# Evacuation of the pairwise-product PSUM banks split between ScalarE and VectorE by step, with the start-up clearing and PE warm-up targets rearranged to match

A Trainium2 kernel in raw Bass, reviewed for correctness before it was run.

## The reference

~~~python
import numpy as np
import jax
import jax.numpy as jnp
def _softmax(x, axis=-1):
    return jax.nn.softmax(x, axis=axis)
def _gelu(x):
    return jax.nn.gelu(x, approximate=True)
def _silu(x):
    return jax.nn.silu(x)
def _sigmoid(x):
    return jax.nn.sigmoid(x)
def _layernorm(x, axis=-1, eps=1e-05):
    m = jnp.mean(x, axis=axis, keepdims=True)
    v = jnp.var(x, axis=axis, keepdims=True)
    return (x - m) / jnp.sqrt(v + eps)
def _scatter_add(tgt, idx, src, axis=0):
    return tgt.at[idx].add(src)
def _segment_sum(src, seg, n):
    return jax.ops.segment_sum(src, seg, n)
kernel_name = 'mk_dlrm_tower_d1_rec_r8_ae7144'
def setup_inputs(seed: int=0):
    np.random.seed(seed)
    _w = jnp.asarray
    def _rec_inputs():
        import jax
        import jax.numpy as jnp
        _tk = jax.random.key(seed)
        ids = jnp.stack([jax.random.randint(jax.random.fold_in(_tk, 200 + f), (2048,), 0, v, jnp.int32) for f, v in enumerate([1250, 1250, 1000, 125000, 12500, 1000, 1250, 1250, 12500, 1250, 1000, 1250, 1000, 1000, 1000, 1000, 1250, 1250, 12500, 1000, 1250, 12500, 1250, 1000, 12500, 1000])], axis=1)
        tbl_0 = 0.05 * jax.random.normal(jax.random.fold_in(_tk, 500 + 0), (1250, 128), jnp.float32)
        tbl_1 = 0.05 * jax.random.normal(jax.random.fold_in(_tk, 500 + 1), (1250, 128), jnp.float32)
        tbl_2 = 0.05 * jax.random.normal(jax.random.fold_in(_tk, 500 + 2), (1000, 128), jnp.float32)
        tbl_3 = 0.05 * jax.random.normal(jax.random.fold_in(_tk, 500 + 3), (125000, 128), jnp.float32)
        tbl_4 = 0.05 * jax.random.normal(jax.random.fold_in(_tk, 500 + 4), (12500, 128), jnp.float32)
        tbl_5 = 0.05 * jax.random.normal(jax.random.fold_in(_tk, 500 + 5), (1000, 128), jnp.float32)
        tbl_6 = 0.05 * jax.random.normal(jax.random.fold_in(_tk, 500 + 6), (1250, 128), jnp.float32)
        tbl_7 = 0.05 * jax.random.normal(jax.random.fold_in(_tk, 500 + 7), (1250, 128), jnp.float32)
        tbl_8 = 0.05 * jax.random.normal(jax.random.fold_in(_tk, 500 + 8), (12500, 128), jnp.float32)
        tbl_9 = 0.05 * jax.random.normal(jax.random.fold_in(_tk, 500 + 9), (1250, 128), jnp.float32)
        tbl_10 = 0.05 * jax.random.normal(jax.random.fold_in(_tk, 500 + 10), (1000, 128), jnp.float32)
        tbl_11 = 0.05 * jax.random.normal(jax.random.fold_in(_tk, 500 + 11), (1250, 128), jnp.float32)
        tbl_12 = 0.05 * jax.random.normal(jax.random.fold_in(_tk, 500 + 12), (1000, 128), jnp.float32)
        tbl_13 = 0.05 * jax.random.normal(jax.random.fold_in(_tk, 500 + 13), (1000, 128), jnp.float32)
        tbl_14 = 0.05 * jax.random.normal(jax.random.fold_in(_tk, 500 + 14), (1000, 128), jnp.float32)
        tbl_15 = 0.05 * jax.random.normal(jax.random.fold_in(_tk, 500 + 15), (1000, 128), jnp.float32)
        tbl_16 = 0.05 * jax.random.normal(jax.random.fold_in(_tk, 500 + 16), (1250, 128), jnp.float32)
        tbl_17 = 0.05 * jax.random.normal(jax.random.fold_in(_tk, 500 + 17), (1250, 128), jnp.float32)
        tbl_18 = 0.05 * jax.random.normal(jax.random.fold_in(_tk, 500 + 18), (12500, 128), jnp.float32)
        tbl_19 = 0.05 * jax.random.normal(jax.random.fold_in(_tk, 500 + 19), (1000, 128), jnp.float32)
        tbl_20 = 0.05 * jax.random.normal(jax.random.fold_in(_tk, 500 + 20), (1250, 128), jnp.float32)
        tbl_21 = 0.05 * jax.random.normal(jax.random.fold_in(_tk, 500 + 21), (12500, 128), jnp.float32)
        tbl_22 = 0.05 * jax.random.normal(jax.random.fold_in(_tk, 500 + 22), (1250, 128), jnp.float32)
        tbl_23 = 0.05 * jax.random.normal(jax.random.fold_in(_tk, 500 + 23), (1000, 128), jnp.float32)
        tbl_24 = 0.05 * jax.random.normal(jax.random.fold_in(_tk, 500 + 24), (12500, 128), jnp.float32)
        tbl_25 = 0.05 * jax.random.normal(jax.random.fold_in(_tk, 500 + 25), (1000, 128), jnp.float32)
        _rk = jax.random.fold_in(_tk, 7)
        r_dense_features = -0.000292821 + 1.00034 * jax.random.normal(jax.random.fold_in(_rk, 101), (2048, 128), jnp.float32)
        W_top1 = 0.0405887 * jax.random.normal(jax.random.fold_in(_tk, 801), (607, 512), jnp.float32)
        W_top2 = 0.0441942 * jax.random.normal(jax.random.fold_in(_tk, 802), (512, 256), jnp.float32)
        W_top3 = 0.0625 * jax.random.normal(jax.random.fold_in(_tk, 803), (256, 1), jnp.float32)
        b_top1 = jnp.zeros((512,), jnp.float32)
        b_top2 = jnp.zeros((256,), jnp.float32)
        return (r_dense_features, ids, tbl_0, tbl_1, tbl_2, tbl_3, tbl_4, tbl_5, tbl_6, tbl_7, tbl_8, tbl_9, tbl_10, tbl_11, tbl_12, tbl_13, tbl_14, tbl_15, tbl_16, tbl_17, tbl_18, tbl_19, tbl_20, tbl_21, tbl_22, tbl_23, tbl_24, tbl_25, W_top1, b_top1, W_top2, b_top2, W_top3)
    r_dense_features, ids, tbl_0, tbl_1, tbl_2, tbl_3, tbl_4, tbl_5, tbl_6, tbl_7, tbl_8, tbl_9, tbl_10, tbl_11, tbl_12, tbl_13, tbl_14, tbl_15, tbl_16, tbl_17, tbl_18, tbl_19, tbl_20, tbl_21, tbl_22, tbl_23, tbl_24, tbl_25, W_top1, b_top1, W_top2, b_top2, W_top3 = _rec_inputs()
    def _L0_rec_setup():
        import jax, jax.numpy as jnp
        import numpy as np
        F = 26
        _TRIU_I, _TRIU_J = np.triu_indices(F + 1, k=1)
        key = jax.random.key(seed)
        k1, k2 = jax.random.split(key)
        B, D = (4096, 128)
        dense_features = jax.random.normal(k1, (B, D), dtype=jnp.float32)
        sparse_features = jax.random.normal(k2, (B, F, D), dtype=jnp.float32)
        return {'dense_features': dense_features, 'sparse_features': sparse_features}
    _L0_rec_all = _L0_rec_setup()
    _L0_rec_in = {k: v for k, v in _L0_rec_all.items() if k in ()}
    del _L0_rec_all
    return {'r_dense_features': r_dense_features, 'ids': ids, 'tbl_0': tbl_0, 'tbl_1': tbl_1, 'tbl_2': tbl_2, 'tbl_3': tbl_3, 'tbl_4': tbl_4, 'tbl_5': tbl_5, 'tbl_6': tbl_6, 'tbl_7': tbl_7, 'tbl_8': tbl_8, 'tbl_9': tbl_9, 'tbl_10': tbl_10, 'tbl_11': tbl_11, 'tbl_12': tbl_12, 'tbl_13': tbl_13, 'tbl_14': tbl_14, 'tbl_15': tbl_15, 'tbl_16': tbl_16, 'tbl_17': tbl_17, 'tbl_18': tbl_18, 'tbl_19': tbl_19, 'tbl_20': tbl_20, 'tbl_21': tbl_21, 'tbl_22': tbl_22, 'tbl_23': tbl_23, 'tbl_24': tbl_24, 'tbl_25': tbl_25, 'W_top1': W_top1, 'b_top1': b_top1, 'W_top2': W_top2, 'b_top2': b_top2, 'W_top3': W_top3}
def reference(r_dense_features, ids, tbl_0, tbl_1, tbl_2, tbl_3, tbl_4, tbl_5, tbl_6, tbl_7, tbl_8, tbl_9, tbl_10, tbl_11, tbl_12, tbl_13, tbl_14, tbl_15, tbl_16, tbl_17, tbl_18, tbl_19, tbl_20, tbl_21, tbl_22, tbl_23, tbl_24, tbl_25, W_top1, b_top1, W_top2, b_top2, W_top3):
    import jax
    import jax.numpy as jnp
    def _L0_rec_ref(dense_features, sparse_features):
        import jax, jax.numpy as jnp
        import numpy as np
        F = 26
        _TRIU_I, _TRIU_J = np.triu_indices(F + 1, k=1)
        combined = jnp.concatenate([dense_features[:, None, :], sparse_features], axis=1)
        interactions = jnp.einsum('bfd,bgd->bfg', combined, combined)
        interactions_flat = interactions[:, _TRIU_I, _TRIU_J]
        return jnp.concatenate([dense_features, interactions_flat], axis=1)
    e = jnp.stack([tbl_0[ids[:, 0]], tbl_1[ids[:, 1]], tbl_2[ids[:, 2]], tbl_3[ids[:, 3]], tbl_4[ids[:, 4]], tbl_5[ids[:, 5]], tbl_6[ids[:, 6]], tbl_7[ids[:, 7]], tbl_8[ids[:, 8]], tbl_9[ids[:, 9]], tbl_10[ids[:, 10]], tbl_11[ids[:, 11]], tbl_12[ids[:, 12]], tbl_13[ids[:, 13]], tbl_14[ids[:, 14]], tbl_15[ids[:, 15]], tbl_16[ids[:, 16]], tbl_17[ids[:, 17]], tbl_18[ids[:, 18]], tbl_19[ids[:, 19]], tbl_20[ids[:, 20]], tbl_21[ids[:, 21]], tbl_22[ids[:, 22]], tbl_23[ids[:, 23]], tbl_24[ids[:, 24]], tbl_25[ids[:, 25]]], axis=1)
    z = _L0_rec_ref(r_dense_features, e)
    z = z.reshape(z.shape[0], -1)
    h = jnp.concatenate([z, r_dense_features], axis=1)
    h = jnp.maximum(h @ W_top1 + b_top1, 0.0)
    h = jnp.maximum(h @ W_top2 + b_top2, 0.0)
    y = h @ W_top3
    return y
_drawn_inputs = setup_inputs
def setup_inputs(seed=0):
    import zlib
    import numpy as np
    out = dict(_drawn_inputs(seed))
    spreads = {'b_top1': (0.0, 0.1), 'b_top2': (0.0, 0.1)}
    factors = {}
    for name, (base, spread) in spreads.items():
        noise = np.random.default_rng([zlib.crc32(name.encode()), seed]).standard_normal(out[name].shape)
        drawn = base * np.exp(spread * noise) if base else spread * noise
        out[name] = jnp.asarray(drawn.astype(out[name].dtype))
    for name, factor in factors.items():
        out[name] = (out[name] * factor).astype(out[name].dtype)
    return out
~~~

## The kernel before

This version passed the check below.

~~~python
from contextlib import ExitStack
import concourse.bass as bass
from concourse import mybir
F32 = mybir.dt.float32
F32R = mybir.dt.float32r
I32 = mybir.dt.int32
U32 = mybir.dt.uint32
ALU = mybir.AluOpType
ACT = mybir.ActivationFunctionType
P = 128
LOOKUP_TABLES = [2, 5, 10, 12, 13, 14, 15, 19, 23, 25]
ROWS = 45
GROUP = 8
def build(nc, aps, out):
    ids = aps["ids"]
    B, NTAB = ids.shape
    D = aps["r_dense_features"].shape[1]
    assert D == P
    F = NTAB + 1
    NA = F - 1
    H1 = aps["W_top1"].shape[1]
    H2 = aps["W_top2"].shape[1]
    PAIRS = F * (F - 1) // 2
    TILE = P
    T = 2
    BS = T * TILE
    NB = B // BS
    NTILE = B // TILE
    NL = len(LOOKUP_TABLES)
    GATHER_TABLES = [f for f in range(NTAB) if f not in LOOKUP_TABLES]
    NG = len(GATHER_TABLES)
    VP = 125
    KT = aps[f"tbl_{LOOKUP_TABLES[0]}"].shape[0] // VP
    assert all(aps[f"tbl_{f}"].shape[0] == VP * KT for f in LOOKUP_TABLES)
    VP16 = VP // 16 * 16
    CH = 2
    SLOTS = 3
    KC = KT // CH
    QUAD = 4
    QW = 32
    NI = BS // QUAD
    STEPS = 4
    GROUPS_STEP = NI // STEPS
    K_PAIR = [(k, min(P, PAIRS - k)) for k in range(0, PAIRS, P)]
    KX = len(K_PAIR)
    NU = 4
    COUPLES_OF = [range(NA // 2 * b // NU, NA // 2 * (b + 1) // NU) for b in range(NU)]
    assert max(len(c) for c in COUPLES_OF) <= 4
    PAIR0 = [F * a - a * (a + 1) // 2 for a in range(F)]
    XGROUPS = [list(range(g, min(g + 4, NG + 1))) for g in range(0, NG + 1, 4)]
    NX = len(XGROUPS)
    RING = 4
    IDS_SLOTS = 3
    WARM_UP = 16
    assert (NL, NX, H1 // P, H2 // P, NG % GROUP) == (10, 5, 4, 2, 0)
    def stages():
        def lookups(n, *tables):
            for m in tables:
                if n < NB:
                    yield "lookup", n, m, 0
        def rows(n, t, *groups):
            for g in groups:
                if n < NB:
                    yield "rows", n, t, g
        def layer(stage, n, *blocks):
            for b in blocks:
                if n >= 0:
                    yield stage, n, b, 0
        yield from lookups(0, *range(NL - 2))
        yield from rows(0, 0, 0, 1)
        yield from lookups(0, NL - 2)
        yield from rows(0, 0, 2, 3, 4)
        yield from lookups(0, NL - 1)
        for n in range(NB):
            yield "products", n, 0, 0
            yield from lookups(n + 1, 0)
            yield from layer("layer1", n - 1, 0)
            yield from lookups(n + 1, 1)
            yield from layer("layer1", n - 1, 1)
            yield from lookups(n + 1, 2)
            yield "products", n, 1, 0
            if n == 0:
                yield from lookups(n + 1, 3)
            yield from rows(n, 1, 0, 1)
            yield from layer("layer1", n - 1, 2)
            if n > 0:
                yield from lookups(n + 1, 3)
            yield from rows(n, 1, 2, 3)
            yield from layer("layer1", n - 1, 3)
            yield from rows(n, 1, 4)
            yield from lookups(n + 1, 4)
            if n == NB - 1:
                yield from layer("layer2", n - 1, 0)
            yield "products", n, 2, 0
            yield from lookups(n + 1, 5)
            if n < NB - 1:
                yield from layer("layer2", n - 1, 0)
            yield from lookups(n + 1, 6)
            yield from layer("layer2", n - 1, 1)
            yield from lookups(n + 1, 7)
            if n < NB - 1:
                yield from layer("layer3", n - 1, 0)
            yield "products", n, 3, 0
            if n == NB - 1:
                yield from layer("layer3", n - 1, 0)
            yield from lookups(n + 1, 8)
            yield from layer("unblock", n, 0, 1)
            yield from rows(n + 1, 0, 0, 1)
            yield from layer("unblock", n, 2, 3)
            yield from rows(n + 1, 0, 2, 3, 4)
            yield from lookups(n + 1, 9)
            yield from layer("pairs", n, 0, 1, 2)
        yield from layer("layer1", NB - 1, 0, 1, 2, 3)
        yield from layer("layer2", NB - 1, 0, 1)
        yield from layer("layer3", NB - 1, 0)
    RING_STAGES = ("rows", "lookup", "unblock", "pairs", "layer1", "layer2", "layer3")
    USE = {}
    for stage in stages():
        if stage[0] in RING_STAGES:
            USE[stage] = len(USE)
    def filled(*stage):
        return USE[stage] + 1
    def emptied(*stage):
        return USE[stage] % RING, USE[stage] // RING + 1
    def rows_on_vector(t, g):
        return g == 1 or (t, g) == (1, 3)
    def unblock_on_vector(b):
        return b % 2 == 1
    FROM_RAW = [0, 2, 4, 6]
    LO_ON_VECTOR = [m for m in range(NL) if m not in FROM_RAW] + FROM_RAW[:2]
    LO_ON_GPSIMD = FROM_RAW[2:]
    FIRST_GROUPS_BEHIND = {1: 0, 2: 3, 3: 6, 4: 9}
    with ExitStack() as ctx:
        def sb(name, shape, dt=F32):
            return ctx.enter_context(nc.sbuf_tensor(name, shape, dt))
        def sem(name):
            return ctx.enter_context(nc.semaphore(name))
        ident = sb("ident", [P, P])
        ids_all = sb("ids_all", [P, NTILE, NTAB], I32)
        ids_spread = sb("ids_spread", [P, IDS_SLOTS, BS], I32)
        vrow_i = sb("vrow_i", [VP, KT], I32)
        vrow = sb("vrow", [VP, KT])
        table_hi = sb("table_hi", [VP, NL, KT, D], F32R)
        table_lo = sb("table_lo", [VP, NL, KT, D], F32R)
        onehot = sb("onehot", [VP, SLOTS, KC, BS], F32R)
        rows = sb("rows", [P, ROWS, D])
        dense = sb("dense", [P, 2, D])
        XT = sb("xt", [D, 2, BS, F])
        A = sb("A", [P, NA, NI])
        pairs_and_more = sb("pairs_and_more", [NI + 1, QUAD, PAIRS])
        x_dense = sb("x_dense", [P, 2, BS])
        x = sb("x", [P, KX, BS])
        h1 = sb("h1", [P, H1 // P, BS])
        w1 = sb("w1", [P, 1 + KX, H1])
        w2 = sb("w2", [P, H1 // P, H2])
        w3 = sb("w3", [P, H2 // P])
        b1 = sb("b1", [P, H1 // P])
        b2 = sb("b2", [P, H2 // P])
        h2 = x[:, 0:H2 // P, :]
        pairs = pairs_and_more[0:NI]
        beside_pairs = pairs_and_more[NI:].rearrange("p j x -> p (j x)")
        y_row = beside_pairs[:, 0:BS]
        IDS_ROWS = BS // D
        IDS0 = ROWS - NL * IDS_ROWS
        def ids_place(u):
            if u < NL:
                place = rows[:, IDS0 + IDS_ROWS * u:IDS0 + IDS_ROWS * (u + 1), :]
                return place.rearrange("p k d -> p (k d)").bitcast(I32)
            return ids_spread[:, (u - NL) % IDS_SLOTS, :]
        W = KT * D
        h1_flat, w1_flat, w2_flat = (t[:].rearrange("p k s -> p (k s)") for t in (h1, w1, w2))
        late_xt = XT[:, 1].rearrange("p s f -> p (s f)")
        raw_place = dict(zip(FROM_RAW, [h1_flat[:, 0:W], w1_flat[:, 0:W], w1_flat[:, W:2 * W], w2_flat[:, 0:W]]))
        for i, m in enumerate(m for m in range(NL) if m not in FROM_RAW):
            raw_place[m] = late_xt[:, i * W:(i + 1) * W]
        raw = [raw_place[m][0:VP].rearrange("p (k d) -> p k d", k=KT) for m in range(NL)]
        w1_again = w2_flat[:, 0:H1]
        ring = ctx.enter_context(nc.psum_tensor("ring", [P, RING, 512], F32))
        idb = ctx.enter_context(nc.psum_tensor("idb", [P, 2, 512], F32))
        gram = ctx.enter_context(nc.psum_tensor("gram", [P, 2, 512], F32))
        ids_landed = sem("ids_landed")
        first_ids_landed = [sem(f"first_ids_landed{m}") for m in range(NL)]
        ids_spread_landed = [sem(f"ids_spread_landed{q}") for q in range(IDS_SLOTS)]
        idb_ready = sem("idb_ready")
        rows_landed = [[sem(f"rows_landed{q}_{u}") for u in range(NG // GROUP)] for q in range(3)]
        dense_landed = [sem(f"dense_landed{q}") for q in range(2)]
        raw_landed = [sem(f"raw_landed{m}") for m in range(NL)]
        w1_landed = sem("w1_landed")
        weights_landed = sem("weights_landed")
        const_ready = sem("const_ready")
        vrow_ready = sem("vrow_ready")
        pads_cleared = sem("pads_cleared")
        hi_ready = sem("hi_ready")
        lo_by_vector = sem("lo_by_vector")
        lo_by_gpsimd = sem("lo_by_gpsimd")
        w1_ready = sem("w1_ready")
        onehot_ready = sem("onehot_ready")
        chunk_used = sem("chunk_used")
        ring_filled = sem("ring_filled")
        ring_emptied = [sem(f"ring_emptied{q}") for q in range(RING)]
        gram_ready = sem("gram_ready")
        gram_act = sem("gram_act")
        gram_dve = sem("gram_dve")
        y_stored = sem("y_stored")
        block = ctx.enter_context(nc.Block())
        def lo_ready(m):
            if m in LO_ON_GPSIMD:
                return lo_by_gpsimd, LO_ON_GPSIMD.index(m) + 1
            return lo_by_vector, LO_ON_VECTOR.index(m) + 1
        def product_views(n, s, j):
            dst = A[QW * j:QW * j + F, :, s * GROUPS_STEP:(s + 1) * GROUPS_STEP].rearrange("b a g -> b g a")
            src = gram[QW * j:QW * j + F, s % 2, 0:GROUPS_STEP * NA].rearrange("b (g a) -> b g a", a=NA)
            return dst, src
        def unblocked_views(b, ps):
            for i, u in enumerate(COUPLES_OF[b]):
                for a, p0 in ((2 * u, 0), (2 * u + 1, NI)):
                    blk = ps[p0:p0 + NI, i * P:(i + 1) * P].rearrange("p (j b) -> p j b", j=QUAD)
                    yield pairs[:, :, PAIR0[a]:PAIR0[a] + NA - a], blk[:, :, a + 1:F]
        def rows_view(n, t, g):
            f0, f1 = XGROUPS[g][0], XGROUPS[g][-1] + 1
            return XT[:, n % 2, t * TILE:(t + 1) * TILE, f0:f1].rearrange("d s f -> d f s")
        @block.sync
        def _(sp):
            def spread_ids(u):
                if u >= NL + IDS_SLOTS:
                    sp.wait_ge(idb_ready, u - IDS_SLOTS + 1)
                n, m = divmod(u, NL)
                f = LOOKUP_TABLES[m]
                src = aps["ids_t"][f:f + 1, n * BS:(n + 1) * BS].to_broadcast([P, BS])
                sp.dma_start(ids_place(u), src).then_inc(
                    first_ids_landed[u] if u < NL else ids_spread_landed[(u - NL) % IDS_SLOTS], 16)
            def load_raw(m):
                src = aps[f"tbl_{LOOKUP_TABLES[m]}"].rearrange("(p k) d -> p k d", k=KT)
                for part in (slice(0, VP16), slice(VP16, VP)):
                    sp.dma_start(raw[m][part], src[part]).then_inc(raw_landed[m], 16)
            def load_dense(k):
                if k >= 2:
                    sp.wait_ge(ring_filled, filled("rows", (k - 2) // T, (k - 2) % T, 0))
                sp.dma_start(dense[:, k % 2], aps["r_dense_features"][k * TILE:(k + 1) * TILE, :]).then_inc(
                    dense_landed[k % 2], 16)
            sp.dma_start(ids_all[:], ids.rearrange("(t p) f -> p t f", p=P)).then_inc(ids_landed, 16)
            for m in range(NL):
                spread_ids(m)
                load_raw(m)
            load_dense(0)
            load_dense(1)
            for u in range(NL, NL + IDS_SLOTS):
                spread_ids(u)
            W1, W2 = aps["W_top1"], aps["W_top2"]
            def load_weights():
                for m in FROM_RAW[1:]:
                    sp.wait_ge(*lo_ready(m))
                sp.dma_start(w1[:, 0], W1[0:D, :]).then_inc(w1_landed, 16)
                sp.dma_start(w1_again, W1[D + PAIRS:2 * D + PAIRS, :]).then_inc(w1_landed, 16)
                for k, (k0, w) in enumerate(K_PAIR):
                    sp.dma_start(w1[0:w, 1 + k], W1[D + k0:D + k0 + w, :]).then_inc(weights_landed, 16)
                with nc.allow_non_contiguous_dma(reason="biases and W3: a few hundred single values, once"):
                    sp.dma_start(w3[:], aps["W_top3"].rearrange("(k p) o -> p (k o)", p=P)).then_inc(weights_landed, 16)
                    sp.dma_start(b1[:], aps["b_top1"].rearrange("(n p) -> p n", p=P)).then_inc(weights_landed, 16)
                    sp.dma_start(b2[:], aps["b_top2"].rearrange("(n p) -> p n", p=P)).then_inc(weights_landed, 16)
            def load_w2():
                sp.wait_ge(w1_ready, 1)
                sp.dma_start(w2[:], W2.rearrange("(k p) n -> p k n", p=P)).then_inc(weights_landed, 16)
            for stage, n, a, b in stages():
                u = n * NL + a + 2 + IDS_SLOTS
                if stage == "lookup" and NL + IDS_SLOTS <= u < NB * NL:
                    spread_ids(u)
                if stage == "rows" and b == 0 and n * T + a + 2 < NTILE:
                    load_dense(n * T + a + 2)
                if (stage, n, a) == ("lookup", 1, 3):
                    load_weights()
                if (stage, n, a) == ("lookup", 1, 7):
                    load_w2()
        @block.gpsimd
        def _(pool):
            def lower_part(m):
                pool.wait_ge(hi_ready, m + 1)
                pool.tensor_tensor(table_lo[:, m], raw[m], table_hi[:, m].bitcast(F32), ALU.subtract).then_inc(
                    lo_by_gpsimd, 1)
            def wait_for_turn(group):
                if group in FIRST_GROUPS_BEHIND:
                    pool.wait_ge(ring_filled, filled("lookup", 0, FIRST_GROUPS_BEHIND[group], 0))
                elif group > 0:
                    pool.wait_ge(gram_ready, group - 4)
            def gathers(k):
                for g, f in enumerate(GATHER_TABLES):
                    i = k * NG + g
                    if g % GROUP == 0:
                        wait_for_turn(i // GROUP)
                    u, first = divmod(i - IDS0, IDS_ROWS)
                    if 0 <= u < NL and first == 0:
                        pool.wait_ge(idb_ready, u + 1)
                    if i >= ROWS and (i == ROWS or bank_of(i - ROWS) != bank_of(i - ROWS - 1)):
                        pool.wait_ge(ring_filled, filled("rows", *bank_of(i - ROWS)))
                    pool.indirect_dma_start(
                        rows[:, i % ROWS, :], None, aps[f"tbl_{f}"],
                        bass.IndirectOffsetOnAxis(ap=ids_all[:, k, f:f + 1].bitcast(U32), axis=0),
                    ).then_inc(rows_landed[k % 3][g // GROUP], 16)
            def bank_of(i):
                k, g = divmod(i, NG)
                return k // T, k % T, (1 + g) // 4
            pool.iota(vrow_i[:], pattern=[[1, KT]], base=0, channel_multiplier=KT).then_inc(const_ready, 1)
            pool.memset(ident[:], 0.0).then_inc(const_ready, 1)
            pool.wait_ge(const_ready, 2)
            pool.affine_select(out=ident[:], in_=ident[:], compare_op=ALU.not_equal, fill=1.0, base=0,
                               pattern=[[-1, P]], channel_multiplier=1).then_inc(const_ready, 1)
            pool.wait_ge(ids_landed, 16)
            for k in range(NTILE):
                gathers(k)
                if k == T - 1:
                    for m in LO_ON_GPSIMD:
                        lower_part(m)
        @block.tensor
        def _(pe):
            def claim(*stage):
                u = USE[stage]
                if u >= RING:
                    pe.wait_ge(ring_emptied[u % RING], u // RING)
                return ring[:, u % RING, :]
            def wait_emptied(*stage):
                place, count = emptied(*stage)
                pe.wait_ge(ring_emptied[place], count)
            def lookup(n, m):
                ps = claim("lookup", n, m, 0)[:, 0:BS]
                u = n * NL + m
                from_raw = n == 0 and m in FROM_RAW
                if from_raw:
                    pe.wait_ge(raw_landed[m], 32)
                elif n == (m in FROM_RAW):
                    pe.wait_ge(*lo_ready(m))
                for c in range(CH):
                    pe.wait_ge(onehot_ready, CH * u + c + 1)
                    for k in range(KC):
                        chosen = onehot[:, (CH * u + c) % SLOTS, k, :]
                        first, final = c == 0 and k == 0, c == CH - 1 and k == KC - 1
                        if from_raw:
                            last = pe.matmul(ps, raw[m][:, c * KC + k, :], chosen.bitcast(F32), start=first, stop=final)
                        else:
                            pe.matmul(ps, table_hi[:, m, c * KC + k, :], chosen, start=first, stop=False)
                            last = pe.matmul(ps, table_lo[:, m, c * KC + k, :], chosen, start=False, stop=final)
                    last.then_inc(chunk_used if c < CH - 1 else ring_filled, 1)
            def gathered_first_for(g):
                groups_of = [{(row - 1) // GROUP for row in bank if row} for bank in XGROUPS]
                return sorted(groups_of[g] - set().union(*groups_of[:g]))
            def transpose_rows(n, t, g):
                k = n * T + t
                if g == 0:
                    pe.wait_ge(dense_landed[k % 2], 16 * (k // 2 + 1))
                for u in gathered_first_for(g):
                    pe.wait_ge(rows_landed[k % 3][u], 16 * GROUP * (k // 3 + 1))
                ps = claim("rows", n, t, g)
                for i, row in enumerate(XGROUPS[g]):
                    src = rows[:, (k * NG + row - 1) % ROWS, :] if row else dense[:, k % 2, :]
                    last = pe.transpose(ps[:, i * P:(i + 1) * P], src, ident[:])
                last.then_inc(ring_filled, 1)
            def products(n, s):
                step = n * STEPS + s
                if s == 0:
                    wait_emptied("lookup", n, NL - 1, 0)
                if s % 2 == 0:
                    wait_emptied("rows", n, s // 2, NX - 2)
                    wait_emptied("rows", n, s // 2, NX - 1)
                if step >= 2:
                    pe.wait_ge(gram_act, step - 1)
                    pe.wait_ge(gram_dve, step - 1)
                for g in range(GROUPS_STEP):
                    for j in range(QUAD):
                        sample = XT[:, n % 2, (s * GROUPS_STEP + g) * QUAD + j, :]
                        last = pe.matmul(gram[QW * j:QW * j + F, s % 2, g * NA:(g + 1) * NA], sample, sample[:, 0:NA],
                                         start=True, stop=True)
                last.then_inc(gram_ready, 1)
            def unblock(n, b):
                if b == 0:
                    pe.wait_ge(gram_act, (n + 1) * STEPS)
                    pe.wait_ge(gram_dve, (n + 1) * STEPS)
                ps = claim("unblock", n, b, 0)
                for i, u in enumerate(COUPLES_OF[b]):
                    couple = A[:, 2 * u:2 * u + 2, :].rearrange("p a g -> p (a g)")
                    last = pe.transpose(ps[:, i * P:(i + 1) * P], couple, ident[:])
                last.then_inc(ring_filled, 1)
            def transpose_pairs(n, k):
                if k == 0:
                    wait_emptied("unblock", n, NU - 2, 0)
                    wait_emptied("unblock", n, NU - 1, 0)
                k0, w = K_PAIR[k]
                ps = claim("pairs", n, k, 0)
                for j in range(QUAD):
                    last = pe.transpose(ps[0:w, j * NI:(j + 1) * NI], pairs[:, j, k0:k0 + w], ident[0:NI, 0:NI])
                last.then_inc(ring_filled, 1)
            def layer1(n, b):
                if b == 0:
                    if n == 0:
                        pe.wait_ge(w1_ready, 1)
                        pe.wait_ge(weights_landed, 16 * N_WEIGHTS)
                    wait_emptied("pairs", n, KX - 1, 0)
                ps = claim("layer1", n, b, 0)[:, 0:BS]
                pe.matmul(ps, w1[:, 0, b * P:(b + 1) * P], x_dense[:, n % 2, :], start=True, stop=False)
                for k, (k0, w) in enumerate(K_PAIR):
                    last = pe.matmul(ps, w1[0:w, 1 + k, b * P:(b + 1) * P], x[0:w, k, :], start=False, stop=(k == KX - 1))
                last.then_inc(ring_filled, 1)
            def layer2(n, b):
                if b == 0:
                    wait_emptied("layer1", n, H1 // P - 1, 0)
                ps = claim("layer2", n, b, 0)
                for k in range(H1 // P):
                    last = pe.matmul(ps[:, 0:BS], w2[:, k, b * P:(b + 1) * P], h1[:, k, :], start=(k == 0),
                                     stop=(k == H1 // P - 1))
                last.then_inc(ring_filled, 1)
            def layer3(n):
                wait_emptied("layer2", n, H2 // P - 1, 0)
                ps = claim("layer3", n, 0, 0)
                for k in range(H2 // P):
                    last = pe.matmul(ps[0:1, 0:BS], w3[:, k:k + 1], h2[:, k, :], start=(k == 0), stop=(k == H2 // P - 1))
                last.then_inc(ring_filled, 1)
            pe.wait_ge(const_ready, 3)
            for _ in range(WARM_UP):
                pe.transpose(gram[:, 0, 0:P], ident[:], ident[:])
            pe.wait_ge(pads_cleared, 1)
            for stage, n, a, b in stages():
                if stage == "lookup":
                    lookup(n, a)
                elif stage == "rows":
                    transpose_rows(n, a, b)
                elif stage == "products":
                    products(n, a)
                elif stage == "unblock":
                    unblock(n, a)
                elif stage == "pairs":
                    transpose_pairs(n, a)
                elif stage == "layer1":
                    layer1(n, a)
                elif stage == "layer2":
                    layer2(n, a)
                elif stage == "layer3":
                    layer3(n)
        @block.scalar
        def _(act):
            def bank(*stage):
                act.wait_ge(ring_filled, filled(*stage))
                return ring[:, USE[stage] % RING, :]
            def left(*stage):
                return ring_emptied[emptied(*stage)[0]]
            def upper_part(m):
                act.wait_ge(raw_landed[m], 32)
                act.copy(table_hi[:, m], raw[m]).then_inc(hi_ready, 1)
            def lay_out_ids(u):
                if u < NL:
                    act.wait_ge(first_ids_landed[u], 16)
                else:
                    act.wait_ge(ids_spread_landed[(u - NL) % IDS_SLOTS], 16 * ((u - NL) // IDS_SLOTS + 1))
                if u >= 2:
                    act.wait_ge(onehot_ready, CH * (u - 1))
                act.copy(idb[:, u % 2, 0:BS], ids_place(u)).then_inc(idb_ready, 1)
            def store_lookup(n, m):
                ps = bank("lookup", n, m, 0)
                act.copy(XT[:, n % 2, :, 1 + NG + m], ps[:, 0:BS]).then_inc(left("lookup", n, m, 0), 1)
            def store_rows(n, t, g):
                ps = bank("rows", n, t, g)
                if g == 0:
                    beat = x_dense[:, n % 2].rearrange("d (j i) -> d j i", j=QUAD)
                    act.copy(beat[:, :, t * (NI // T):(t + 1) * (NI // T)], ps[:, 0:P].rearrange("d (i j) -> d j i", j=QUAD))
                f = len(XGROUPS[g])
                act.copy(rows_view(n, t, g), ps[:, 0:f * P].rearrange("d (f s) -> d f s", f=f)).then_inc(
                    left("rows", n, t, g), 1)
            def store_products(n, s):
                act.wait_ge(gram_ready, n * STEPS + s + 1)
                act.copy(*product_views(n, s, 2))
                act.copy(*product_views(n, s, 3)).then_inc(gram_act, 1)
            def store_unblocked(n, b):
                ps = bank("unblock", n, b, 0)
                for dst, src in unblocked_views(b, ps):
                    last = act.copy(dst, src)
                last.then_inc(left("unblock", n, b, 0), 1)
            def store_pairs(n, k):
                w = K_PAIR[k][1]
                ps = bank("pairs", n, k, 0)
                act.copy(x[0:w, k, :], ps[0:w, 0:BS]).then_inc(left("pairs", n, k, 0), 1)
            def store_layer(stage, n, b, h_next, bias):
                ps = bank(stage, n, b, 0)
                act.activation(h_next[:, b, :], ps[:, 0:BS], ACT.Relu, bias=bias[:, b:b + 1]).then_inc(left(stage, n, b, 0), 1)
            def store_y(n):
                ps = bank("layer3", n, 0, 0)
                if n:
                    act.wait_ge(y_stored, 16 * n)
                act.copy(y_row.rearrange("o (i j) -> o j i", j=QUAD),
                         ps[0:1, 0:BS].rearrange("o (j i) -> o j i", j=QUAD)).then_inc(left("layer3", n, 0, 0), 1)
                place, count = emptied("layer3", n, 0, 0)
                act.wait_ge(ring_emptied[place], count)
                act.dma_start(out[n * BS:(n + 1) * BS, :].rearrange("s o -> o s"), y_row).then_inc(y_stored, 16)
            act.wait_ge(const_ready, 3)
            act.copy(x[:, 0, 0:P], ident[:])
            act.wait_ge(pads_cleared, 1)
            for m in (0, 1):
                lay_out_ids(m)
                upper_part(m)
            for stage, n, a, b in stages():
                if stage == "lookup":
                    if n * NL + a + 2 < NB * NL:
                        lay_out_ids(n * NL + a + 2)
                    if n == 0 and a + 2 < NL:
                        upper_part(a + 2)
                    store_lookup(n, a)
                elif stage == "rows" and not rows_on_vector(a, b):
                    store_rows(n, a, b)
                elif stage == "products":
                    store_products(n, a)
                elif stage == "unblock" and not unblock_on_vector(a):
                    store_unblocked(n, a)
                elif stage == "pairs":
                    store_pairs(n, a)
                elif stage == "layer1":
                    store_layer(stage, n, a, h1, b1)
                elif stage == "layer2":
                    store_layer(stage, n, a, h2, b2)
                elif stage == "layer3":
                    store_y(n)
            act.wait_ge(y_stored, 16 * NB)
        @block.vector
        def _(dve):
            def lower_part(m):
                dve.wait_ge(hi_ready, m + 1)
                dve.tensor_tensor(table_lo[:, m], raw[m], table_hi[:, m].bitcast(F32), ALU.subtract).then_inc(
                    lo_by_vector, 1)
            def one_hot(u, *chunks):
                dve.wait_ge(idb_ready, u + 1)
                for c in chunks:
                    v, d = divmod(CH * u + c - SLOTS, CH)
                    if v >= 0 and d < CH - 1:
                        dve.wait_ge(chunk_used, v * (CH - 1) + d + 1)
                    elif v >= 0:
                        dve.wait_ge(ring_filled, filled("lookup", v // NL, v % NL, 0))
                    dve.tensor_tensor(onehot[:, (CH * u + c) % SLOTS],
                                      idb[0:VP, u % 2, 0:BS].unsqueeze(1).to_broadcast([VP, KC, BS]),
                                      vrow[:, c * KC:(c + 1) * KC].unsqueeze(2).to_broadcast([VP, KC, BS]),
                                      ALU.is_equal).then_inc(onehot_ready, 1)
            def store_products(n, s):
                dve.wait_ge(gram_ready, n * STEPS + s + 1)
                dve.tensor_copy(*product_views(n, s, 0))
                dve.tensor_copy(*product_views(n, s, 1)).then_inc(gram_dve, 1)
            def store_rows(n, t, g):
                dve.wait_ge(ring_filled, filled("rows", n, t, g))
                place, _ = emptied("rows", n, t, g)
                f = len(XGROUPS[g])
                dve.tensor_copy(rows_view(n, t, g),
                                ring[:, place, 0:f * P].rearrange("d (f s) -> d f s", f=f)).then_inc(ring_emptied[place], 1)
            def store_unblocked(n, b):
                dve.wait_ge(ring_filled, filled("unblock", n, b, 0))
                place, _ = emptied("unblock", n, b, 0)
                for dst, src in unblocked_views(b, ring[:, place, :]):
                    last = dve.tensor_copy(dst, src)
                last.then_inc(ring_emptied[place], 1)
            dve.memset(A[:], 0.0).then_inc(pads_cleared, 1)
            dve.wait_ge(const_ready, 1)
            dve.tensor_copy(vrow[:], vrow_i[:]).then_inc(vrow_ready, 1)
            dve.wait_ge(vrow_ready, 1)
            one_hot(0, 0, 1)
            for stage, n, a, b in stages():
                if stage == "lookup":
                    u = n * NL + a + 1
                    if u < NB * NL:
                        one_hot(u, 0)
                        if u < NL and u not in FROM_RAW:
                            lower_part(u)
                        elif u >= NL and u - NL in FROM_RAW[:2]:
                            lower_part(u - NL)
                        one_hot(u, 1)
                    if (n, a) == (1, 5):
                        dve.wait_ge(w1_landed, 32)
                        dve.tensor_tensor(w1[:, 0], w1[:, 0], w1_again, ALU.add).then_inc(w1_ready, 1)
                elif stage == "rows" and rows_on_vector(a, b):
                    store_rows(n, a, b)
                elif stage == "unblock" and unblock_on_vector(a):
                    store_unblocked(n, a)
                elif stage == "products":
                    store_products(n, a)
N_WEIGHTS = 7
_OUTS = [((2048, 1), 'float32')]
_INS = (["r_dense_features", "ids"] + [f"tbl_{i}" for i in range(26)]
        + ["W_top1", "b_top1", "W_top2", "b_top2", "W_top3"])
def w1_order():
    ntab, d = 26, P
    nf = ntab + 1
    feature_of = [0] + [f + 1 for f in range(ntab) if f not in LOOKUP_TABLES] + [f + 1 for f in LOOKUP_TABLES]
    row_of = {ab: d + i for i, ab in enumerate((a, b) for a in range(nf) for b in range(a + 1, nf))}
    pair_rows = [row_of[tuple(sorted((feature_of[a], feature_of[b])))] for a in range(nf) for b in range(a + 1, nf)]
    return list(range(d)) + pair_rows + list(range(d + len(pair_rows), 2 * d + len(pair_rows)))
def kernel(**inputs):
    import numpy as np
    import concourse.bacc as bacc
    from concourse import mybir as mb
    from concourse.bass_utils import run_bass_kernel_spmd
    nc = bacc.Bacc("TRN2", target_bir_lowering=False, num_devices=1)
    arrays, aps = {}, {}
    laid_out = {name: inputs[name] for name in _INS}
    laid_out["ids_t"] = np.asarray(inputs["ids"]).T
    laid_out["W_top1"] = np.asarray(inputs["W_top1"])[w1_order()]
    for name in laid_out:
        a = np.ascontiguousarray(laid_out[name])
        arrays[f"in_{name}"] = a
        aps[name] = nc.dram_tensor(f"in_{name}", a.shape, mb.dt.from_np(a.dtype), kind="ExternalInput").ap()
    shape, dtype = _OUTS[0]
    out = nc.dram_tensor("out_y", shape, mb.dt.from_np(np.dtype(dtype)), kind="ExternalOutput").ap()
    build(nc, aps, out)
    r = run_bass_kernel_spmd(nc, [arrays], core_ids=[0])
    return r.results[0]["out_y"]
~~~

## The change

Each products step used to be drained from `gram` by four copies, two on ScalarE and two on VectorE, one per 32-partition block. The change drains a whole step with one 128-partition copy: ScalarE takes even steps (bank 0) and VectorE takes odd steps (bank 1), which cuts the copies per engine to a quarter and gives each bank a single reader. Because the pad partitions are now copied too, `gram` is zeroed once at the start instead of `A`. The PE warm-up moves from `gram` to `idb` so that it does not disturb the cleared pads.

~~~diff
--- before.py
+++ after.py
@@ -206,12 +206,11 @@
         def lo_ready(m):
             if m in LO_ON_GPSIMD:
                 return lo_by_gpsimd, LO_ON_GPSIMD.index(m) + 1
             return lo_by_vector, LO_ON_VECTOR.index(m) + 1
-        def product_views(n, s, j):
-            dst = A[QW * j:QW * j + F, :, s * GROUPS_STEP:(s + 1) * GROUPS_STEP].rearrange("b a g -> b g a")
-            src = gram[QW * j:QW * j + F, s % 2, 0:GROUPS_STEP * NA].rearrange("b (g a) -> b g a", a=NA)
-            return dst, src
+        def product_views(s):
+            dst = A[:, :, s * GROUPS_STEP:(s + 1) * GROUPS_STEP].rearrange("p a g -> p g a")
+            return dst, gram[:, s % 2, 0:GROUPS_STEP * NA].rearrange("p (g a) -> p g a", a=NA)
         def unblocked_views(b, ps):
             for i, u in enumerate(COUPLES_OF[b]):
                 for a, p0 in ((2 * u, 0), (2 * u + 1, NI)):
                     blk = ps[p0:p0 + NI, i * P:(i + 1) * P].rearrange("p (j b) -> p j b", j=QUAD)
@@ -360,20 +359,19 @@
                 if s % 2 == 0:
                     wait_emptied("rows", n, s // 2, NX - 2)
                     wait_emptied("rows", n, s // 2, NX - 1)
                 if step >= 2:
-                    pe.wait_ge(gram_act, step - 1)
-                    pe.wait_ge(gram_dve, step - 1)
+                    pe.wait_ge(gram_act if s % 2 == 0 else gram_dve, step // 2)
                 for g in range(GROUPS_STEP):
                     for j in range(QUAD):
                         sample = XT[:, n % 2, (s * GROUPS_STEP + g) * QUAD + j, :]
                         last = pe.matmul(gram[QW * j:QW * j + F, s % 2, g * NA:(g + 1) * NA], sample, sample[:, 0:NA],
                                          start=True, stop=True)
                 last.then_inc(gram_ready, 1)
             def unblock(n, b):
                 if b == 0:
-                    pe.wait_ge(gram_act, (n + 1) * STEPS)
-                    pe.wait_ge(gram_dve, (n + 1) * STEPS)
+                    pe.wait_ge(gram_act, (n + 1) * STEPS // 2)
+                    pe.wait_ge(gram_dve, (n + 1) * STEPS // 2)
                 ps = claim("unblock", n, b, 0)
                 for i, u in enumerate(COUPLES_OF[b]):
                     couple = A[:, 2 * u:2 * u + 2, :].rearrange("p a g -> p (a g)")
                     last = pe.transpose(ps[:, i * P:(i + 1) * P], couple, ident[:])
@@ -413,9 +411,9 @@
                     last = pe.matmul(ps[0:1, 0:BS], w3[:, k:k + 1], h2[:, k, :], start=(k == 0), stop=(k == H2 // P - 1))
                 last.then_inc(ring_filled, 1)
             pe.wait_ge(const_ready, 3)
             for _ in range(WARM_UP):
-                pe.transpose(gram[:, 0, 0:P], ident[:], ident[:])
+                pe.transpose(idb[:, 0, 0:P], ident[:], ident[:])
             pe.wait_ge(pads_cleared, 1)
             for stage, n, a, b in stages():
                 if stage == "lookup":
                     lookup(n, a)
@@ -463,10 +461,9 @@
                 act.copy(rows_view(n, t, g), ps[:, 0:f * P].rearrange("d (f s) -> d f s", f=f)).then_inc(
                     left("rows", n, t, g), 1)
             def store_products(n, s):
                 act.wait_ge(gram_ready, n * STEPS + s + 1)
-                act.copy(*product_views(n, s, 2))
-                act.copy(*product_views(n, s, 3)).then_inc(gram_act, 1)
+                act.copy(*product_views(s)).then_inc(gram_act, 1)
             def store_unblocked(n, b):
                 ps = bank("unblock", n, b, 0)
                 for dst, src in unblocked_views(b, ps):
                     last = act.copy(dst, src)
@@ -501,9 +498,9 @@
                         upper_part(a + 2)
                     store_lookup(n, a)
                 elif stage == "rows" and not rows_on_vector(a, b):
                     store_rows(n, a, b)
-                elif stage == "products":
+                elif stage == "products" and a % 2 == 0:
                     store_products(n, a)
                 elif stage == "unblock" and not unblock_on_vector(a):
                     store_unblocked(n, a)
                 elif stage == "pairs":
@@ -534,10 +531,9 @@
                                       vrow[:, c * KC:(c + 1) * KC].unsqueeze(2).to_broadcast([VP, KC, BS]),
                                       ALU.is_equal).then_inc(onehot_ready, 1)
             def store_products(n, s):
                 dve.wait_ge(gram_ready, n * STEPS + s + 1)
-                dve.tensor_copy(*product_views(n, s, 0))
-                dve.tensor_copy(*product_views(n, s, 1)).then_inc(gram_dve, 1)
+                dve.tensor_copy(*product_views(s)).then_inc(gram_dve, 1)
             def store_rows(n, t, g):
                 dve.wait_ge(ring_filled, filled("rows", n, t, g))
                 place, _ = emptied("rows", n, t, g)
                 f = len(XGROUPS[g])
@@ -548,9 +544,9 @@
                 place, _ = emptied("unblock", n, b, 0)
                 for dst, src in unblocked_views(b, ring[:, place, :]):
                     last = dve.tensor_copy(dst, src)
                 last.then_inc(ring_emptied[place], 1)
-            dve.memset(A[:], 0.0).then_inc(pads_cleared, 1)
+            dve.memset(gram[:], 0.0).then_inc(pads_cleared, 1)
             dve.wait_ge(const_ready, 1)
             dve.tensor_copy(vrow[:], vrow_i[:]).then_inc(vrow_ready, 1)
             dve.wait_ge(vrow_ready, 1)
             one_hot(0, 0, 1)
@@ -570,9 +566,9 @@
                 elif stage == "rows" and rows_on_vector(a, b):
                     store_rows(n, a, b)
                 elif stage == "unblock" and unblock_on_vector(a):
                     store_unblocked(n, a)
-                elif stage == "products":
+                elif stage == "products" and a % 2 == 1:
                     store_products(n, a)
 N_WEIGHTS = 7
 _OUTS = [((2048, 1), 'float32')]
 _INS = (["r_dense_features", "ids"] + [f"tbl_{i}" for i in range(26)]
~~~

## The check

The check is the build for the chip, then a run in the instruction-level simulator with its race detector on. The run must end, and the outputs must be finite and agree with the reference within bounds. The ways it can end:

A. it passes
B. a data race: two accesses to the same memory (SBUF, PSUM or DRAM) that nothing orders, a PSUM bank conflict among them
C. a semaphore race: a wait that different increments can meet, or an increment or clear that is not ordered with a wait and can change what the wait sees
D. deadlock or hang: instructions wait on each other for ever, whether the build finds the cycle, the simulator stops, or the run times out
E. NaN or inf turns up in an output or on the way
F. wrong values: finite, but they differ from the reference by more than the check allows
G. a read of memory that was never written or still holds another tile's data, or an access out of bounds
H. the build refuses the kernel: no space, an operand or instruction that the hardware rules do not allow, or a check of the builder such as low-precision accumulation
I. the chip stops the program with an error

## The review, before the run

**Constants.** BS=256, NB=8, STEPS=4, NI=64, GROUPS_STEP=16, NA=26 and F=27. A step fills 416 of the 512 columns of one `gram` bank.

**Warm-up target (least trusted).** PE now runs sixteen `pe.transpose(idb[:, 0, 0:P], ident[:], ident[:])` after `pe.wait_ge(const_ready, 3)`. None of them increments a semaphore. The next writer of that bank is ScalarE: `lay_out_ids(0)` does `act.copy(idb[:, u % 2, 0:BS], ids_place(u))` with u=0, which covers the same 128 columns.

ScalarE has passed three waits by then:
- `const_ready` ≥ 3 comes from GpSimd.
- `pads_cleared` ≥ 1 comes from the VectorE memset, which itself waits for nothing.
- `first_ids_landed[0]` ≥ 16 comes from a DMA that SP issues without waiting for PE.

The `if u >= 2` wait does not apply to u=0, and no PE increment is behind any of these waits. PE's own `pe.wait_ge(pads_cleared, 1)` comes after the warm-up, and it makes PE wait for VectorE rather than signalling anyone.

The first PE increment ScalarE sees is `ring_filled` in `store_lookup(0, 0)`, after it has already written `idb` for u=0, 1 and 2. VectorE's `one_hot(0, 0, 1)` reads `idb` bank 0 after `idb_ready` ≥ 1, which only ScalarE raises, so that read is also unordered against the warm-up.

The timing gives no margin either. Both engines start from `const_ready` ≥ 3, and sixteen cold fp32 transposes last on the order of microseconds. The Trainium skill's "DMA: Bandwidth & Descriptors" puts a small DMA at about 2 µs, so the ids probably land while PE is still writing. By "PSUM — Partial Sum Buffer" of the Trainium skill, a TensorE write and a ScalarE write in one bank and quadrant at once is a collision. A late transpose would also replace sample ids with zeros and ones.

The old target, `gram[:, 0]`, was next written by PE itself, so the old version needed no edge. A `ring` slot would have kept that property.

**`gram` pads.** `dve.memset(gram[:], 0.0).then_inc(pads_cleared, 1)` precedes every products matmul, since PE waits on `pads_cleared` before the stages. Rows 27–31 of each block are never named by a matmul output. `start=True` clears written-bits, not data, so they stay zero. Safe.

**`gram` reuse.** For even steps PE waits `gram_act` ≥ step//2. Step 2 needs 1 (step 0 drained) and step 4 needs 2 (steps 0 and 2). For odd steps, step 3 needs `gram_dve` ≥ 1 and step 5 needs 2. The bank is s % 2, so each wait covers exactly the last reader of that bank. Safe.

**`A`.** The memset is gone, but four steps of 16 groups write all 64 groups, all 26 columns and all 128 partitions before `unblock`. That stage waits `(n + 1) * STEPS // 2` = 2(n+1) on both semaphores, and each engine adds exactly two per block. Overwriting `A` for block n+1 waits on `gram_ready` from PE products, which follow the unblock transposes in PE order. Safe.

**Views.** Both sides of `product_views(s)` are [128, 16, 26]. ScalarE and VectorE write disjoint group ranges of `A`. Safe.

**Other counts.** `gram_ready` still rises once per step, so the GpSimd gather waits are unchanged. No wait lacks its increments, so no deadlock appears.

**Build and numerics.** The memset and copies are fp32 PSUM accesses by VectorE and ScalarE, which are allowed. Arithmetic is unchanged apart from copying zero pads.

The race detector should object to `idb` bank 0 between the PE warm-up and ScalarE's first id copy, or VectorE's first read. If it did not, damaged ids would give wrong values.

Chances: A 6%, B 87%, C 1%, D 1%, E 1%, F 2%, G 1%, H 1%, I 0%.

Forecast: B.

## The result

The version failed with a data race.

~~~text
PsumBankConflict: PSUM bank conflict (core 0): Activation WRITE(idb) and the earlier PE WRITE(idb) both use PSUM bank 4, partitions 0-31, and nothing orders them: the earlier instruction is PE instruction #16 and engine Activation is only synchronized with PE instructions through #0. Two engines may not access one 2048-byte PSUM bank within the same 32-partition quadrant at the same time, reads included and whether or not their bytes overlap (here partitions 0-127 on PE and 0-127 on Activation): the bank is one single-ported RAM per partition and the hardware does not arbitrate. On trn2 the NEFF runs to completion and NRT reports TRAINIUM_NC_ERROR_TYPE_PSUM_COLLISION (NRT_EXEC_COMPLETED_WITH_ERR, code 1004), a colliding read can return corrupted data and a colliding Activation or DVE write is mostly dropped; measured for every pairing of a PE write, an Activation read or write and a DVE read or write in one block, clean across quadrants and across banks. Order the two with a semaphore wait, or put them on different banks. (neuron-cc's scheduler fences such pairs, in a pass concourse does not run; Tile serializes the accesses to each PSUM bank.)
Prior Instruction I-1169 :  PE Matmult out=[dt.float32@idb_set:[[1024, 128], [1, 128]]] in=[dt.float32@ident_set:[[128, 128], [1, 128]], dt.float32@ident_set:[[128, 128], [1, 128]]] start_tensor_calc=True stop_tensor_calc=True is_transpose=True tile_size=(128, 128) tile_position=(0, 0) 
Current Instruction I-5771 : ACT TensorCopy wait:S[first_ids_landed0]>=16 out=[dt.float32@idb_set:[[1024, 128], [1, 256]]] in=[dt.int32@rows_set+3200:[[5760, 128], [1, 256]]]  update:S[idb_ready]++1
~~~

## The repair

A later version passed the same check. Against the failing version:

~~~diff
--- before.py
+++ after.py
@@ -412,7 +412,7 @@
                 last.then_inc(ring_filled, 1)
             pe.wait_ge(const_ready, 3)
             for _ in range(WARM_UP):
-                pe.transpose(idb[:, 0, 0:P], ident[:], ident[:])
+                pe.transpose(ring[:, RING - 1, 0:P], ident[:], ident[:])
             pe.wait_ge(pads_cleared, 1)
             for stage, n, a, b in stages():
                 if stage == "lookup":
~~~

## Why

**The fault.** The change gives the PE warm-up a new target:

`pe.transpose(idb[:, 0, 0:P], ident[:], ident[:])`

It runs `WARM_UP = 16` times, raises no semaphore, and waits only for `const_ready` ≥ 3. The next writer of that bank is ScalarE, in `lay_out_ids(0)`:

`act.copy(idb[:, u % 2, 0:BS], ids_place(u)).then_inc(idb_ready, 1)`

With u = 0 this covers columns 0–255 of `idb` bank 0; the transposes cover columns 0–127 of the same bank, on all 128 partitions.

**Why nothing orders them.** Before that copy ScalarE waits on three semaphores:
- `const_ready` is raised by GpSimd.
- `pads_cleared` is raised by VectorE's memset, which waits for nothing.
- `first_ids_landed[0]` is raised by a DMA that SP issues without waiting for PE.

The `if u >= 2` wait is skipped at u = 0, and no PE increment lies behind any of the three. PE's own `pe.wait_ge(pads_cleared, 1)` comes after the transposes and tells ScalarE nothing.

**Reading the message.** Its numbers agree with this.
- `ring` takes four banks, so `idb` starts at bank 4.
- The ScalarE input is `rows_set+3200`. `IDS_ROWS` is 256/128 = 2, `IDS0` is 45 − 10·2 = 25, and 25·128 = 3200, which is `ids_place(0)`.
- The wait printed on it is `first_ids_landed0` ≥ 16, and Activation is "only synchronized with PE instructions through #0".

VectorE's first read of that bank, in `one_hot(0, 0, 1)`, had the same gap. It waits for `idb_ready`, which only ScalarE raises.

**Why the warm-up moved at all.** `gram` is now zeroed by VectorE, because its pad rows are copied into `A` and have to have been written. Sixteen transposes of `ident` into `gram[:, 0]` could collide with that memset, or land after it and leave ones in the pads (which end up in columns that `unblocked_views` does not read). In the version before, the first to touch `gram[:, 0]` after the warm-up was PE itself, and ScalarE and VectorE reached it only after `gram_ready`. The fault is the choice of `idb`, whose next writer after the warm-up is not PE.

**The repair.** One line changes: the target becomes `ring[:, RING - 1, 0:P]`, which is slot 3. `stages()` begins with the lookups of block 0, so `USE` is 3 for the lookup with m = 3, the first user of that slot. `claim` does not wait for u < `RING`, and PE fills the slot itself, in program order after the warm-up. That lookup's first matmul has `start=first` true, so the warm-up's contents are overwritten. The first other engine to touch the slot is ScalarE in `store_lookup(0, 3)`, after `ring_filled` ≥ 4, which PE raises on the last matmul of that lookup. So a PE completion now stands between the warm-up and the first access to its bank by any other engine.

This is a cure and not a silencing: PE no longer names `idb` anywhere, and both the ScalarE write and the VectorE read lose their unordered partner.

**What has nothing to do with it.** The repair leaves the rest of the change alone, and that version passed. The single `product_views(s)` copy, the even/odd split, the halved `gram_act` and `gram_dve` counts, and the memset of `gram` in place of `A` therefore pass this check as written.

Raising a semaphore on the last transpose into `idb` and making ScalarE wait for it would also order the pair (not run).

**Not settled.** The message says that nothing orders the two writes. It does not say how far they overlapped in time, or what the outputs would have been.

## On a chip

It can do harm on a chip: the Trainium skill's page "PSUM — Partial Sum Buffer" says the hardware neither arbitrates nor stalls when TensorE and ScalarE write one bank and quadrant at once, that the run ends with status 1004, and that the colliding ScalarE write is mostly dropped. From the code, a transpose that lands after the copy would put zeros and ones over the ids of the first 128 samples for the first lookup. Nothing shown says whether the two meet on a real chip, since that depends on timing.

## The review in hindsight

The forecast and the cause were both right. The deciding step was to ask, for the bank the warm-up had moved to, who writes it next and which PE increment that writer has seen: "None of them increments a semaphore", followed by the list of ScalarE's three waits and their raisers. Noting that the `if u >= 2` wait does not apply to u = 0 closed the one remaining path.

The comparison with the old target ("was next written by PE itself, so the old version needed no edge") and the remark that a `ring` slot would keep that property match the repair that passed.

One step was weaker than the rest. "The timing gives no margin either" rests on an estimate: the duration of the fp32 transposes was not worked out, and the ids DMA may start well before `const_ready` reaches 3. The forecast did not need it, because the message reports the absence of an order.

## What to carry to other kernels

When scratch or warm-up work moves to another PSUM bank, find the next access to that bank by each other engine, and name the increment by which that engine learns that the work is done. A wait on the scratch engine's own side does not count. The `ring` slot here needs no semaphore of its own because PE is the next to write it and ScalarE reaches it after PE's later increment; check both points, and any access by another engine that is not ordered before the scratch work, as with the memset of `gram`. Check the first trip separately, since reuse waits such as `if u >= 2` are skipped there.
